# A change to a kernel

A Trainium2 kernel in Tile for eight cores. Each change is traced through the code before it is run; then its result is given, and at the end why.

## The inputs

From the reference program:

~~~python
kernel_name = 'mk_perceiver_d1_seqx_r8_8704a6'
~~~

The reference program's inputs, by name, type and shape, before any split over the cores:

~~~text
x: bfloat16 [1, 64, 256]
ctx_2048: bfloat16 [1, 6272, 256]
L0_xattn_Wq: bfloat16 [256, 256]
L0_xattn_Wk: bfloat16 [256, 256]
L0_xattn_Wv: bfloat16 [256, 256]
L0_attn_wq_codes: bfloat16 [256, 2048]
L0_attn_wq_scales: bfloat16 [8, 2048]
L0_attn_bq: bfloat16 [2048]
L0_attn_wk_codes: bfloat16 [256, 2048]
L0_attn_wk_scales: bfloat16 [8, 2048]
L0_attn_bk: bfloat16 [2048]
L0_attn_wv_codes: bfloat16 [256, 2048]
L0_attn_wv_scales: bfloat16 [8, 2048]
L0_attn_bv: bfloat16 [2048]
L0_attn_wo_codes: bfloat16 [2048, 256]
L0_attn_wo_scales: bfloat16 [64, 256]
L0_attn_bo: bfloat16 [256]
L0_ffn_gate_w: bfloat16 [8, 256]
L0_ffn_gate_bias: bfloat16 [8]
L0_ffn_shared_gw: bfloat16 [704, 256]
L0_ffn_shared_dw: bfloat16 [256, 352]
L0_ffn_up_w: bfloat16 [8, 352, 256]
L0_ffn_down_w: bfloat16 [8, 256, 176]
~~~

## The kernel

This version passes the check below. Parts that the changes do not touch are left out, as marked.

~~~python
import numpy as np
import ml_dtypes
import concourse.bass as bass
from concourse import mybir
BF = mybir.dt.bfloat16
F32 = mybir.dt.float32
AF = mybir.ActivationFunctionType
ALU = mybir.AluOpType
AX = mybir.AxisListType
ALL = ("core_a", "core_b", "hbm")
GROUPS = [list(range(8))]
def input_shard_spec():
    return {
        "ctx_2048": (None, ALL, None),
        "L0_attn_wq_codes": (None, ALL),
        "L0_attn_wq_scales": (None, ALL),
        "L0_attn_bq": (ALL,),
        "L0_attn_wk_codes": (None, ALL),
        "L0_attn_wk_scales": (None, ALL),
        "L0_attn_bk": (ALL,),
        "L0_attn_wv_codes": (None, ALL),
        "L0_attn_wv_scales": (None, ALL),
        "L0_attn_bv": (ALL,),
        "L0_attn_wo_codes": (ALL, None),
        "L0_attn_wo_scales": (ALL, None),
        "L0_ffn_shared_dw": (None, ALL),
        "L0_ffn_up_w": (ALL, None, None),
        "L0_ffn_down_w": (ALL, None, None),
    }
MAX_LN = 40.0
CH = ((0, 384), (384, 416))
def _consts():
    p = np.arange(128)
    m = np.arange(128)
    ident = np.eye(128)
    cb = -np.ones((128, 128)) / 256.0
    ca = ident + cb
    blk = (p[:, None] // 8 == m[None, :] // 8) / 8.0
    ones = np.ones((128, 128)) / 256.0
    rep = ((p[:, None] == m[None, :] % 32) & (p[:, None] < 16)) * 1.0
    ssm = (p[:, None] // 8 == np.arange(32)[None, :]) / 8.0
    qm = ((p[:, None] // 8) % 8 == np.arange(8)[None, :]) * 1.0
    a = np.concatenate([ident, ca, cb, blk, ones, rep, ssm, qm], axis=1)
    bcm = np.zeros((128, 4, 128))
    for c in range(4):
        for g in range(16):
            bcm[32 * c + g, c, 8 * g:8 * g + 8] = 1.0
    r = p % 16
    so, sl = np.zeros((128, 4, 32)), np.zeros((128, 4, 32))
    for b in range(4):
        for d in range(8):
            so[:, b, 8 * b + d] = r == d
            sl[:, b, 8 * b + d] = r == 8
    s2 = np.zeros((128, 2, 32))
    for b in range(2):
        for d in range(16):
            s2[:, b, 16 * b + d] = r == d
    tm = ((np.arange(32)[None, :] // 8 == p[:, None] // 32) & (p[:, None] % 32 < 16)) * 1.0
    b = np.concatenate([t.reshape(128, -1) for t in (bcm, so, sl, s2, tm)], axis=1)
    return [np.ascontiguousarray(t.astype(ml_dtypes.bfloat16)) for t in (a, b)]
def kernel(tc, ins, outs):
    nc = tc.nc
    x, ctx, out = ins["x"], ins["ctx_2048"], outs[0]
    V, A, PE, PL, SP = nc.vector, nc.scalar, nc.tensor, nc.gpsimd, nc.sync
    U32 = mybir.dt.uint32
    with (
        tc.sbuf_pool(name="sb", bufs=1) as sb,
        tc.sbuf_pool(name="wk", bufs=10) as wk,
        tc.psum_pool(name="ps", bufs=2) as ps,
        tc.psum_pool(name="pa", bufs=1) as pa,
    ):
        with tc.manual_schedule(engines={mybir.EngineType.PE, mybir.EngineType.Activation, mybir.EngineType.DVE}):
# ... lines 73 to 76 left out
            csa = sb.tile([128, 808], BF, name="csa")
            csa2 = csa[:, 128:808]
            csb = sb.tile([128, 864], BF, name="csb")
            ident, ca, cb, blk, onesm, rep = (csa[:, 128 * i:128 * i + 128] for i in range(6))
            ssm, qm = csa[:, 768:800], csa[:, 800:808]
            bcm = csb[:, 0:512].rearrange("p (c m) -> p c m", c=4)
# ... lines 83 to 86 left out
            def pst(name):
                return ps.tile([128, 2, 512], F32, name=name, tag="s")
            def bank(name, tag, dt=F32):
                return pa.tile([128, 512 if dt == F32 else 1024], dt, name=name, tag=tag)
            ctx_sb = sb.tile([128, 6, 256], BF, name="ctx_sb")
            ctx_tl = sb.tile([16, 256], BF, name="ctx_tl")
            wkv_sb = sb.tile([128, 4, 256], BF, name="wkv_sb")
            wq_sb = sb.tile([128, 2, 256], BF, name="wq_sb")
            x_sb = sb.tile([64, 256], BF, name="x_sb")
# ... lines 96 to 107 left out
            wz = sb.tile([128, 512], BF, name="wz")
            V.memset(wz[:].bitcast(U32), 0)
            warm = pst("warm")
            for i in range(6):
                PE.matmul(warm[:, 0, :], lhsT=wz[:, 0:128], rhs=wz[:], start=True, stop=True)
            e6 = sb.tile([128, 1], F32, name="e6")
            e5 = sb.tile([128, 1], F32, name="e5")
            e11 = sb.tile([128, 1], F32, name="e11")
# ... lines 116 to 118 left out
            vpad = sb.tile([128, 7, 32, 32], BF, name="vpad")
# ... lines 120 to 123 left out
            qmx = sb.tile([128, 8, 64], BF, name="qmx")
            onee = sb.tile([128, 128], BF, name="onee")
            PL.tensor_scalar(onee[:], onesm, 1e-6, None, ALU.mult)
            PL.tensor_copy(qmx[:], qm.unsqueeze(2).to_broadcast([128, 8, 64]))
            wc = [sb.tile([128, 2, 256], BF, name=f"wc{i}") for i in range(4)]
            wsc = [sb.tile([128, 2, 256], BF, name=f"wsc{i}") for i in range(4)]
            w4 = [sb.tile([128, 2, 256], BF, name=f"w4{i}") for i in range(4)]
# ... lines 131 to 135 left out
            bqk = sb.tile([128, 4], BF, name="bqk")
            bvb = sb.tile([128, 2], BF, name="bvb")
            bob = sb.tile([128, 2], BF, name="bob")
# ... lines 139 to 145 left out
            wg = sb.tile([128, 2, 256], BF, name="wg")
            wu = sb.tile([128, 2, 256], BF, name="wu")
            wd = sb.tile([128, 2, 236], BF, name="wd")
# ... lines 149 to 161 left out
            gt = sb.tile([8, 256], BF, name="gt")
            SP.dma_start(out=gt[:], in_=ins["L0_ffn_gate_w"][:, :])
            gb = sb.tile([128, 8], BF, name="gb")
            SP.dma_start(out=gb[:], in_=ins["L0_ffn_gate_bias"][:].partition_broadcast(128))
            oneh = sb.tile([128, 8], BF, name="oneh")
            SP.dma_start(out=oneh[:], in_=eye8[bass.ds(pid, 1), :].to_broadcast([128, 8]))
            wkvT = [sb.tile([128, 2, 2, 128], BF, name=f"wkvT{h}") for h in range(2)]
            wqT = sb.tile([128, 2, 256], BF, name="wqT")
            ctxT = sb.tile([128, 2, 896], BF, name="ctxT")
            PIECES = (((0, 128), (128, 256)), ((0, 416),))
            kh = {(h, k, c): sb.tile([128, n], BF, name=f"kh{h}{k}{c}")
                  for h in range(2) for k in range(2) for c, n in PIECES[k]}
            def kh_at(h, c0, n):
                k = int(c0 >= 384)
                for c, m in PIECES[k]:
                    if c <= c0 - 384 * k < c + m:
                        c1 = c0 - 384 * k - c
                        return kh[h, k, c][:, c1:c1 + n]
            def wkv_t(m, tp):
                for f in range(2):
                    for b in range(2):
                        PE.transpose(tp[:, 256 * f + 128 * b:256 * f + 128 * b + 128],
                                     wkv_sb[:, 2 * m + b, 128 * f:128 * f + 128], ident)
                return lambda: V.tensor_copy(wkvT[m][:].rearrange("p f b o -> p (f b o)"), tp[:, 0:512])
            def ctx_t(k):
                cps = []
                for f in range(2):
                    cp = bank("cp", f"m{f}", BF)
                    for t in range(3):
                        PE.transpose(cp[:, 128 * t:128 * t + 128], ctx_sb[:, 3 * k + t, 128 * f:128 * f + 128], ident)
                    cps.append(cp)
                return cps
            def k_mm(h, k, kp, fs=(0, 1)):
                c0, n = CH[k]
                for f in fs:
                    PE.matmul(kp[:, 0:n], lhsT=wkvT[h][:, f, 0, :], rhs=ctxT[:, f, c0:c0 + n],
                              start=(f == 0), stop=(f == 1))
            def k_tiles():
                return wk.tile([128, 416], BF, name="ksb"), wk.tile([128, 416], BF, name="ksq")
            def k_ss(k, ksq, ss, c0):
                q = CH[k][1] // 4
                for c in range(4):
                    PE.matmul(ss[32 * c:32 * c + 32, c0:c0 + q], lhsT=ssm, rhs=ksq[:, q * c:q * c + q], start=True, stop=True,
                              tile_position=(0, 32 * c), skip_group_check=True)
            def k_rs(ss, n):
                kr = wk.tile([128, 200], F32, name="kr")
                krb = wk.tile([128, 200], BF, name="krb")
                A.activation(kr[:, 0:n], ss[:, 0:n], AF.Ln, bias=e6[:])
                A.activation(krb[:, 0:n], kr[:, 0:n], AF.Exp, scale=-0.5)
                return krb
            def k_fin(h, k, ksb, krb, tag):
                n = CH[k][1]
                q = n // 4
                bc = bank("bc", tag)
                for c in range(4):
                    PE.matmul(bc[:, q * c:q * c + q], lhsT=bcm[:, c, :], rhs=krb, start=True, stop=True)
                return [lambda c=c, m=m: V.tensor_tensor(kh[h, k, c][:], ksb[:, c:c + m], bc[:, c:c + m], ALU.mult)
                        for c, m in PIECES[k]]
            def v_mm(h, t0, n, tag):
                vp = bank("vp", tag)
                for t in range(n):
                    for f in range(2):
                        PE.matmul(vp[:, 128 * t:128 * t + 128], lhsT=ctxT[:, f, 128 * (t0 + t):128 * (t0 + t) + 128],
                                  rhs=wkvT[h][:, f, 1, :], start=(f == 0), stop=(f == 1))
                return vp
            def v_copy(h, t0, n, vp):
                nn = min(n, 6 - t0)
                v = vp[:, 0:128 * n].rearrange("p (t a i d) -> p t a i d", a=8, i=2, d=8)
                for i in range(2):
                    hs = slice(16 * h + i, 16 * h + 16, 2)
                    V.tensor_copy(vpad[:, t0:t0 + nn, hs, 16 * i:16 * i + 8], v[:, 0:nn, :, i, :])
                if t0 + n == 7:
                    for i in range(2):
                        hs = slice(16 * h + i, 16 * h + 16, 2)
                        V.tensor_tensor(vpad[:, 6, hs, 16 * i:16 * i + 8], v[:, nn, :, i, :],
                                        tm[:, hs].unsqueeze(2).to_broadcast([128, 8, 8]), ALU.mult)
                        V.tensor_copy(vpad[:, 6, hs, 16 * i + 8], tm[:, hs])
# ... lines 239 to 243 left out
            xT = sb.tile([128, 2, 64], BF, name="xT")
# ... lines 245 to 258 left out
            xcT = sb.tile([128, 2, 64], BF, name="xcT")
            A.copy(xcT[:].rearrange("p h t -> p (h t)"), xcp[:, 0:128])
            xsq = sb.tile([128, 2, 64], BF, name="xsq")
# ... lines 262 to 276 left out
            qsq = sb.tile([128, 128], BF, name="qsq")
# ... lines 278 to 292 left out
            kr00 = wk.tile([128, 200], F32, name="kr")
            krb00 = wk.tile([128, 200], BF, name="krb")
            qr = sb.tile([128, 128], F32, name="qr")
# ... lines 296 to 299 left out
            qh = [sb.tile([128, 64], BF, name=f"qh{h}") for h in range(2)]
            qb = [sb.tile([128, 8, 64], BF, name=f"qb{h}") for h in range(2)]
# ... lines 302 to 313 left out
            acc = [None, None]
            def pv(h, t, p, col, first, last):
                for o in range(2):
                    for i in range(2):
                        for j in range(4):
                            hh = 8 * o + 2 * j + i
                            cc = col(hh)
                            rhs = p[cc // 512][:, cc % 512:cc % 512 + 64] if type(p) is list else p[:, cc:cc + 64]
                            PE.matmul(acc[h][32 * j:32 * j + 32, 64 * o:64 * o + 64], lhsT=vpad[:, t, 16 * h + hh, :],
                                      rhs=rhs, start=(first and i == 0 and o == 0), stop=(last and i == 1),
                                      tile_position=(0, 32 * j), skip_group_check=True)
            def unit(h, t, parts=1):
# ... lines 326 to 330 left out
                if parts == 2:
                    ph = [wk.tile([128, 512], BF, name=f"ph{i}") for i in range(2)]
# ... lines 333 to 335 left out
                p = wk.tile([128, 1024], BF, name="p")
                A.activation(p[:], s[:].rearrange("p j c -> p (j c)"), AF.Exp, scale=8.0 ** -0.5)
                return p
            def tail():
                s = pst("st")
                for g in range(4):
                    h, jj = g // 2, g % 2
                    PE.matmul(s[32 * g:32 * g + 32, 0, :], lhsT=kh_at(h, 768, 32)[64 * jj:64 * jj + 64, :],
                              rhs=qb[h][64 * jj:64 * jj + 64, :, :].rearrange("p i q -> p (i q)"),
                              start=True, stop=True, tile_position=(64 * jj, 32 * g), skip_group_check=True)
                p = wk.tile([128, 1024], BF, name="p")
                A.activation(p[:, 0:512], s[:, 0, :], AF.Exp, scale=8.0 ** -0.5)
                return p
            attb = sb.tile([128, 2, 64], BF, name="attb")
            lnl = sb.tile([128, 2, 64], F32, name="lnl")
            flag = sb.tile([1, 1], mybir.dt.int32, name="flag")
            def gather(pay, name):
                every = sb.tile([128, 8, 128], BF, name=name)
                with tc.collective(replica_groups=GROUPS, shared_outs=[every[:]], sems=1) as cc_:
                    (recv,) = cc_.sems
                    inc = cc_.remote_dma_broadcast_einops(every[:], pay[:], remote_sem=recv,
                                                          repeat="R (b r) f -> S (R r) b f", sizes={"r": 16})
                    cc_.wait_inc(recv, inc, acquire=[every[:]])
                return every
            def sum8(every, dst, first=True):
                for i in range(2):
                    for j in range(4):
                        PE.matmul(dst[32 * j:32 * j + 32, 0:128], lhsT=sr[:, i, :], rhs=every[:, 2 * j + i, :],
                                  start=(first and i == 0), stop=(i == 1), tile_position=(0, 32 * j), skip_group_check=True)
            def send_half(h):
                mine = sb.tile([128, 128], BF, name=f"mine{h}")
                V.tensor_copy(mine[:], acc[h][:, 0:128])
                return gather(mine, f"every{h}")
            def sum_half(h, every, tags):
                sums = []
                for k, sel in enumerate((sl, so)):
                    sm = bank("sm", tags[k])
                    for b in range(4):
                        for g in range(4):
                            o, bb = g // 2, 4 * (g % 2) + b
                            PE.matmul(sm[32 * g:32 * g + 32, 0:64], lhsT=sel[:, b, :], rhs=every[:, bb, 64 * o:64 * o + 64],
                                      start=(b == 0), stop=(b == 3), tile_position=(0, 32 * g), skip_group_check=True)
                    sums.append(sm)
                    if k == 0:
                        li = sb.tile([128, 64], F32, name=f"li{h}")
                        A.activation(lnl[:, h, :], sm[:, 0:64], AF.Ln)
                        A.activation(li[:], lnl[:, h, :], AF.Exp, scale=-1.0)
                V.tensor_tensor(attb[:, h, :], sums[1][:, 0:64], li[:], ALU.mult)
# ... lines 384 to 387 left out
            bqb = sb.tile([128, 4, 64], BF, name="bqb")
            PL.tensor_scalar(bqb[:, 0:2, :], bqk[:, 0:2].unsqueeze(2).to_broadcast([128, 2, 64]), 128.0 ** -0.5, None, ALU.mult)
            PL.tensor_copy(bqb[:, 2:4, :], bqk[:, 2:4].unsqueeze(2).to_broadcast([128, 2, 64]))
            xo = sb.tile([128, 2, 64], F32, name="xo")
            PL.tensor_tensor(xo[:], xT[:], bob[:].unsqueeze(2).to_broadcast([128, 2, 64]), ALU.add)
            wgT = sb.tile([128, 2, 256], BF, name="wgT")
            wuT = sb.tile([128, 2, 256], BF, name="wuT")
            wdT = sb.tile([128, 2, 256], BF, name="wdT")
            gT = sb.tile([128, 2, 8], BF, name="gT")
            def ffn_weights():
                for (src, dst), tag in zip(((wg, wgT), (wu, wuT)), ("m0", "m1")):
                    tp = bank("tp_f", tag, BF)
                    for f in range(2):
                        for b in range(2):
                            PE.transpose(tp[:, 256 * f + 128 * b:256 * f + 128 * b + 128], src[:, b, 128 * f:128 * f + 128], ident)
                    V.tensor_copy(dst[:].rearrange("p f o -> p (f o)"), tp[:, 0:512])
            def ffn_weights2():
                tp = bank("tp_d", "m0", BF)
                for b in range(2):
                    PE.transpose(tp[:, 128 * b:128 * b + 128], wd[:, b, 0:128], ident)
                    PE.transpose(tp[0:108, 256 + 128 * b:384 + 128 * b], wd[:, b, 128:236], ident)
                A.copy(wdT[:, 0, :], tp[:, 0:256])
                A.copy(wdT[0:108, 1, :], tp[0:108, 256:512])
                tpg = bank("tp_g", "m1", BF)
                for f in range(2):
                    PE.transpose(tpg[:, 8 * f:8 * f + 8], gt[:, 128 * f:128 * f + 128], ident[0:8, 0:8])
                A.copy(gT[:].rearrange("p f e -> p (f e)"), tpg[:, 0:16])
            col = lambda hh: 64 * hh
            tcol = lambda hh: 64 * (hh % 8)
            P = {}
            ss01 = bank("ss01", "m0")
            k_ss(1, ksq01, ss01, 0)
            krb01 = k_rs(ss01, 104)
            P[0] = unit(0, 0)
            kf = k_fin(0, 1, ksb01, krb01[:, 0:104], "m1")
            P[1] = unit(0, 1)
            kp10 = bank("kp10", "a1")
            k_mm(1, 0, kp10)
            kp11 = bank("kp11", "m0")
            k_mm(1, 1, kp11)
            ksb10, ksq10 = k_tiles()
# ... lines 429 to 431 left out
            V.tensor_copy(ksb11[:, 0:416], kp11[:, 0:416])
            V.tensor_tensor(ksq10[:, 0:384], ksb10[:, 0:384], ksb10[:, 0:384], ALU.mult)
            V.tensor_tensor(ksq11[:, 0:416], ksb11[:, 0:416], ksb11[:, 0:416], ALU.mult)
            P[2] = unit(0, 2)
            vp0 = v_mm(0, 0, 3, "m1")
            v_copy(0, 0, 3, vp0)
            P[3] = unit(0, 3)
            acc[0] = bank("acc0", "a0")
            vp1 = v_mm(0, 3, 4, "a1")
            v_copy(0, 3, 4, vp1)
            ss1 = bank("ss1", "m0")
            k_ss(0, ksq10, ss1, 0)
            k_ss(1, ksq11, ss1, 96)
            krb1 = k_rs(ss1, 200)
            P[4] = unit(0, 4)
            pv(0, 0, P[0], col, True, False)
            pv(0, 1, P[1], col, False, False)
            P[5] = unit(0, 5)
            kf0 = k_fin(1, 0, ksb10, krb1[:, 0:96], "m1")
            kf1 = k_fin(1, 1, ksb11, krb1[:, 96:200], "m0")
            for f in kf1 + kf0:
                f()
            pv(0, 2, P[2], col, False, False)
            vp2 = v_mm(1, 3, 4, "a1")
            v_copy(1, 3, 4, vp2)
            P["t"] = tail()
            pv(0, 3, P[3], col, False, False)
            P[6] = unit(1, 0)
            pv(0, 4, P[4], col, False, False)
            vp3 = v_mm(1, 0, 3, "m1")
            v_copy(1, 0, 3, vp3)
            pv(0, 5, P[5], col, False, False)
            P[7] = unit(1, 1)
            pv(0, 6, P["t"], tcol, False, True)
            ev0 = send_half(0)
            acc[1] = bank("acc1", "a1")
            P[8] = unit(1, 2)
            pv(1, 6, P["t"], tcol, True, False)
            pv(1, 0, P[6], col, False, False)
            for t in range(3, 6):
                P[6 + t] = unit(1, t, 2 if t == 5 else 1)
                pv(1, t - 2, P[4 + t], col, False, False)
            pv(1, 4, P[10], col, False, False)
            pv(1, 5, P[11], col, False, True)
            ev1 = send_half(1)
            sum_half(0, ev0, ("m0", "m1"))
            def check_range():
                mxl = sb.tile([128, 1], F32, name="mxl")
                V.tensor_reduce(mxl[:], lnl[:].rearrange("p h t -> p (h t)"), axis=AX.X, op=ALU.max, apply_absolute_value=True)
                bad = sb.tile([128, 1], BF, name="bad")
                V.tensor_scalar(bad[:], mxl[:], MAX_LN, None, ALU.is_gt)
                cnt = bank("cnt", "m0")
                PE.matmul(cnt[0:1, 0:1], lhsT=bad[:], rhs=onesm[:, 0:1], start=True, stop=True)
                V.tensor_scalar(flag[:], cnt[0:1, 0:1], 0.0, None, ALU.is_gt)
            def late(first_run):
                xcA, xcB = bank("xcA", "a0"), pst("xcB")
                def centre(src, h, first, last):
                    for d in (xcA, xcB[:, 0, :]):
                        PE.matmul(d[:, 64 * h:64 * h + 64], lhsT=ca, rhs=src[:, h, :], start=first, stop=False, skip_group_check=True)
                        PE.matmul(d[:, 64 - 64 * h:128 - 64 * h], lhsT=cb, rhs=src[:, h, :], start=False, stop=last,
                                  skip_group_check=True)
                centre(xT, 0, True, False)
                centre(xT, 1, False, False)
                if first_run:
                    ffn_weights()
                centre(attb, 0, False, False)
                if first_run:
                    sum_half(1, ev1, ("m0", "a1"))
                centre(attb, 1, False, True)
                def ln_T(xa, xb, tag, tags):
                    sq = sb.tile([128, 2, 64], BF, name=f"sq_{tag}")
                    A.activation(sq[:].rearrange("p h t -> p (h t)"), xa, AF.Square)
                    xcb = sb.tile([128, 2, 64], BF, name=f"xcb_{tag}")
                    V.tensor_copy(xcb[:].rearrange("p h t -> p (h t)"), xb)
                    vr = bank(f"vr_{tag}", tags[0])
                    for h in range(2):
                        PE.matmul(vr[:, 0:64], lhsT=onesm, rhs=sq[:, h, :], start=(h == 0), stop=(h == 1))
                    r = sb.tile([128, 64], F32, name=f"r_{tag}")
                    A.activation(r[:], vr[:, 0:64], AF.Ln, bias=e5[:])
                    if tags[1] is None:
                        A.activation(r[:], r[:], AF.Exp, scale=-0.5)
                        return xcb, r, None
                    vt = bank(f"vt_{tag}", tags[1])
                    for o in range(2):
                        for h in range(2):
                            PE.matmul(vt[64 * o:64 * o + 64, 0:1], lhsT=sq[:, h, :], rhs=onesm[:, 0:1], start=(h == 0), stop=(h == 1),
                                      tile_position=(0, 64 * o), skip_group_check=True)
                    rt = sb.tile([128, 1], F32, name=f"rt_{tag}")
                    A.activation(rt[:], vt[:, 0:1], AF.Ln, bias=e5[:])
                    A.activation(r[:], r[:], AF.Exp, scale=-0.5)
                    A.activation(rt[:], rt[:], AF.Exp, scale=-0.5)
                    return xcb, r, rt
                xcb2, r2, _ = ln_T(xcA[:, 0:128], xcB[:, 0, 0:128], "l2", ("m0", None))
                qk = bank("qk", "m1")
                vq = bank("vq", "a1")
                for i in range(4):
# ... lines 528 to 532 left out
                qks = sb.tile([128, 4, 64], BF, name="qks")
                V.tensor_tensor(qks[:], qk[:, 0:256].rearrange("p (i t) -> p i t", i=4),
                                r2[:].unsqueeze(1).to_broadcast([128, 4, 64]), ALU.mult)
                V.tensor_tensor(qks[:], qks[:], bqb[:], ALU.add)
                v2 = sb.tile([64, 256], BF, name="v2")
                A.copy(v2[:], vq[0:64, 0:256])
                s2 = bank("s2", "a0")
                for hh in range(2):
                    PE.matmul(s2[64 * hh:64 * hh + 64, 0:64], lhsT=qks[:, hh, :], rhs=qks[:, 2 + hh, :], start=True, stop=True,
                              tile_position=(0, 64 * hh), skip_group_check=True)
                nm = sb.tile([128, 1], F32, name="nm")
                V.tensor_reduce(nm[:], s2[:, 0:64], axis=AX.X, op=ALU.max, negate=True)
                p2 = sb.tile([128, 64], F32, name="p2")
                l2 = sb.tile([128, 1], F32, name="l2")
                A.activation(p2[:], s2[:, 0:64], AF.Exp, bias=nm[:], accum_out=l2[:])
                li2 = sb.tile([128, 1], F32, name="li2")
                V.reciprocal(li2[:], l2[:])
                p2n = sb.tile([128, 64], BF, name="p2n")
                V.scalar_tensor_tensor(p2n[:], p2[:], li2[:], r2[:], ALU.mult, ALU.mult)
                pT = bank("pT", "m0", BF)
                PE.transpose(pT[0:64, 0:128], p2n[:], ident)
                pTs = sb.tile([64, 128], BF, name="pTs")
                V.tensor_copy(pTs[:], pT[0:64, 0:128])
                o2 = bank("o2", "m1")
                for hh in range(2):
                    PE.matmul(o2[:, 64 * hh:64 * hh + 64], lhsT=v2[:, 128 * hh:128 * hh + 128], rhs=pTs[:, 64 * hh:64 * hh + 64],
                              start=True, stop=True)
                o2s = sb.tile([128, 2, 64], BF, name="o2s")
                V.tensor_tensor(o2s[:], o2[:, 0:128].rearrange("p (h t) -> p h t", h=2),
                                bvb[:].unsqueeze(2).to_broadcast([128, 2, 64]), ALU.add)
                po = bank("po", "a1")
                for fh in range(2):
# ... lines 565 to 567 left out
                pay2 = sb.tile([128, 128], BF, name="pay2")
# ... lines 569 to 573 left out
                x1o = sb.tile([128, 2, 64], F32, name="x1o")
# ... lines 575 to 577 left out
                x2b = sb.tile([128, 2, 64], BF, name="x2b")
                V.tensor_tensor(x2b[:], sm2[:, 0:128].rearrange("p (h t) -> p h t", h=2), x1o[:], ALU.add)
                xc3 = [bank("xc3a", "m0"), bank("xc3b", "m1")]
                for d in xc3:
                    PE.matmul(d[:, 0:128], lhsT=ca, rhs=x2b[:].rearrange("p h t -> p (h t)"), start=True, stop=False,
                              skip_group_check=True)
                    for h in range(2):
                        PE.matmul(d[:, 64 - 64 * h:128 - 64 * h], lhsT=cb, rhs=x2b[:, h, :], start=False, stop=(h == 1),
                                  skip_group_check=True)
                xcb3, r3, rt3 = ln_T(xc3[0][:, 0:128], xc3[1][:, 0:128], "l3", ("a1", "a0"))
                gp = bank("gp", "m0")
                up_ = bank("up_", "m1")
                for d, w in ((gp, wgT), (up_, wuT)):
                    for b in range(2):
                        for f in range(2):
                            PE.matmul(d[:, 64 * b:64 * b + 64], lhsT=w[:, f, 128 * b:128 * b + 128], rhs=xcb3[:, f, :],
                                      start=(f == 0), stop=(f == 1))
                gl = pst("gl")[:, 0, :]
                for o in range(2):
                    for f in range(2):
                        PE.matmul(gl[64 * o:64 * o + 64, 0:8], lhsT=xcb3[:, f, :], rhs=gT[:, f, :], start=(f == 0), stop=(f == 1),
                                  tile_position=(0, 64 * o), skip_group_check=True)
                r3b = r3[:].unsqueeze(1).to_broadcast([128, 2, 64])
                g3 = sb.tile([128, 2, 64], F32, name="g3")
                gc = sb.tile([128, 2, 64], F32, name="gc")
                u3 = sb.tile([128, 2, 64], F32, name="u3")
                V.tensor_tensor(g3[:], gp[:, 0:128].rearrange("p (b t) -> p b t", b=2), r3b, ALU.mult)
                V.tensor_scalar(gc[:], g3[:], -80.0, None, ALU.max)
                sc = sb.tile([128, 8], F32, name="sc")
                V.tensor_scalar(sc[:], gl[:, 0:8], rt3[:], -80.0, ALU.mult, ALU.max)
                A.activation(gc[:], gc[:], AF.Exp, scale=-1.0)
                A.activation(sc[:], sc[:], AF.Exp, scale=-1.0)
                A.activation(gc[:], gc[:], AF.Ln, bias=1.0)
                A.activation(gc[:], gc[:], AF.Exp, scale=-1.0)
                V.tensor_tensor(u3[:], up_[:, 0:128].rearrange("p (b t) -> p b t", b=2), r3b, ALU.mult)
                V.tensor_tensor(u3[:], u3[:], g3[:], ALU.mult)
                V.tensor_scalar(sc[:], sc[:], 1.0, None, ALU.add)
                V.reciprocal(sc[:], sc[:])
                sbias = sb.tile([128, 8], F32, name="sbias")
                V.tensor_tensor(sbias[:], sc[:], gb[:], ALU.add)
                hT = sb.tile([128, 2, 64], BF, name="hT")
                V.tensor_tensor(hT[:], gc[:], u3[:], ALU.mult)
                m8 = sb.tile([128, 8], F32, name="m8")
                V.max(m8[:], sbias[:])
                sel = sb.tile([128, 8], F32, name="sel")
                V.scalar_tensor_tensor(sel[:], sbias[:], m8[:, 1:2], sc[:], ALU.is_ge, ALU.mult)
                sm_ = sb.tile([128, 2], F32, name="sm_")
                V.tensor_reduce(sm_[:, 0:1], sel[:], axis=AX.X, op=ALU.add)
                own = sb.tile([128, 8], F32, name="own")
                V.tensor_tensor(own[:], sel[:], oneh[:], ALU.mult)
                V.tensor_reduce(sm_[:, 1:2], own[:], axis=AX.X, op=ALU.add)
                rs = sb.tile([128, 1], F32, name="rs")
                V.reciprocal(rs[:], sm_[:, 0:1])
                we = sb.tile([128, 1], F32, name="we")
                V.tensor_tensor(we[:], rs[:], sm_[:, 1:2], ALU.mult)
                dsh = bank("dsh", "a1")
                dn = bank("dn", "m0")
                for fh in range(2):
                    o = slice(64 * fh, 64 * fh + 64)
                    fs = slice(128 * fh, 128 * fh + 128)
                    PE.matmul(dsh[o, 0:128], lhsT=hT[64:108, 1, :], rhs=wdT[64:108, 1, fs], start=True, stop=True,
                              tile_position=(64, 64 * fh), skip_group_check=True)
                sh = sb.tile([128, 128], F32, name="sh")
                A.copy(sh[:], dsh[:, 0:128])
                for k in range(2):
                    for fh in range(2):
                        o = slice(64 * fh, 64 * fh + 64)
                        fs = slice(128 * fh, 128 * fh + 128)
                        rows = slice(0, (128, 48)[k])
                        PE.matmul(dn[o, 0:128], lhsT=hT[rows, k, :], rhs=wdT[rows, k, fs], start=(k == 0), stop=(k == 1),
                                  tile_position=(0, 64 * fh), skip_group_check=True)
                pay3 = sb.tile([128, 128], BF, name="pay3")
                V.scalar_tensor_tensor(pay3[:], dn[:, 0:128], we[:], sh[:], ALU.mult, ALU.add)
                ev3 = gather(pay3, "ev3")
                fin = bank("fin", "a0")
                for fh in range(2):
                    PE.matmul(fin[64 * fh:64 * fh + 64, 0:128], lhsT=x2b[:, fh, :], rhs=ident, start=True, stop=False,
                              tile_position=(0, 64 * fh), skip_group_check=True)
                sum8(ev3, fin, first=False)
                y = sb.tile([128, 128], BF, name="y")
                V.tensor_copy(y[:], fin[:, 0:128])
                SP.dma_start(out=out[0].rearrange("t (h f) -> h t f", h=2), in_=y[:])
            late(True)
        def guarded():
            ones = sb.tile([128, 128], BF, name="ones")
            mk = sb.tile([128, 4], BF, name="mk")
            oh = sb.tile([128, 2, 2, 32], BF, name="oh")
            V.memset(ones[:], 1.0)
            V.tensor_tensor(mk[:], ident[:, 0:4], ident[:, 64:68], ALU.add)
            V.memset(oh[:], 0.0)
            for o in range(2):
                for i in range(2):
                    V.memset(oh[64 * o:64 * o + 64, o, i, 16 * i + 9:16 * i + 10], 1.0)
            sel9 = sb.tile([128, 128], BF, name="sel9")
            V.tensor_copy(sel9[:].rearrange("p (r d) -> p r d", r=8), ident[:, 9::16].unsqueeze(2).to_broadcast([128, 8, 16]))
            neg = []
            for h in range(2):
                m = sb.tile([128, 16], F32, name=f"m{h}")
                for pr in range(8):
                    jj, i0 = pr // 4, 2 * (pr % 4)
                    r = slice(64 * jj, 64 * jj + 64)
                    s = pst("sg")
                    for k, c, n in ((0, 0, 128), (0, 128, 256), (1, 0, 400)):
                        PE.matmul(s[:, k, c:c + n], lhsT=qb[h][r, i0:i0 + 2, :].rearrange("p i q -> p (i q)"),
                                  rhs=kh[h, k, c][r, 0:n], start=True, stop=True, tile_position=(64 * jj, 0),
                                  skip_group_check=True)
                    for k, n in ((0, 384), (1, 400)):
                        V.tensor_reduce(m[:, 2 * pr + k:2 * pr + k + 1], s[:, k, 0:n], axis=AX.X, op=ALU.max)
                mb = sb.tile([128, 128], BF, name=f"mb{h}")
                V.memset(mb[:], 0.0)
                for jj in range(2):
                    V.tensor_reduce(mb[:, 64 * jj:64 * jj + 4], m[:, 8 * jj:8 * jj + 8].rearrange("p (r k) -> p r k", k=2),
                                    axis=AX.X, op=ALU.max)
                mt = bank("mt", "m0", BF)
                PE.transpose(mt[:, 0:128], mb[:], ident)
                mts = sb.tile([128, 128], BF, name=f"mts{h}")
                V.tensor_scalar(mts[:], mt[:, 0:128], -1.0, None, ALU.mult)
                rx = sb.tile([128, 4, 128], BF, name=f"rx{h}")
                V.tensor_tensor(rx[:], mts[:].unsqueeze(1).to_broadcast([128, 4, 128]),
                                mk[:].unsqueeze(2).to_broadcast([128, 4, 128]), ALU.mult)
                neg.append(rx)
            flat = lambda t: t.rearrange("p i q -> p (i q)")
            for h in range(2):
                acc[h] = bank(f"accg{h}", f"a{h}")
            def scores(d, lhs, rows, h, pos):
                PE.matmul(d, lhsT=lhs, rhs=flat(qb[h][rows, :, :]), start=True, stop=False, tile_position=pos,
                          skip_group_check=True)
                PE.matmul(d, lhsT=ones[rows, 0:lhs.shape[1]], rhs=flat(neg[h][rows, :, :]), start=False, stop=True,
                          tile_position=pos, skip_group_check=True)
            for h in range(2):
                for t in range(6):
                    s = pst("sg")
                    for jj in range(2):
                        r = slice(64 * jj, 64 * jj + 64)
                        scores(s[:, jj, :], kh_at(h, 128 * t, 128)[r, :], r, h, (64 * jj, 0))
                    p = wk.tile([128, 1024], BF, name="p")
                    A.activation(p[:], s[:].rearrange("p j c -> p (j c)"), AF.Exp, scale=8.0 ** -0.5)
                    pv(h, t, p, col, t == 0, False)
            s = pst("sg")
            for g in range(4):
                h, jj = g // 2, g % 2
                r = slice(64 * jj, 64 * jj + 64)
                scores(s[32 * g:32 * g + 32, 0, :], kh_at(h, 768, 32)[r, :], r, h, (64 * jj, 32 * g))
            p = wk.tile([128, 1024], BF, name="p")
            A.activation(p[:, 0:512], s[:, 0, :], AF.Exp, scale=8.0 ** -0.5)
            for h in range(2):
                pv(h, 6, p, tcol, False, False)
                for o in range(2):
                    for i in range(2):
                        for j in range(4):
                            PE.matmul(acc[h][32 * j:32 * j + 32, 64 * o:64 * o + 64], lhsT=oh[:, o, i, :],
                                      rhs=neg[h][:, j, 64 * i:64 * i + 64], start=False, stop=(i == 1),
                                      tile_position=(0, 32 * j), skip_group_check=True)
            for h in range(2):
                ev = send_half(h)
                mn = sb.tile([128, 2, 512], F32, name="mn")
                halves = [flat(ev[:, 4 * k:4 * k + 4, :]) for k in range(2)]
                for rk in range(8):
                    br = pst("br")
                    for k in range(2):
                        PE.matmul(br[:, k, :], lhsT=ident[:, 16 * rk + 9:16 * rk + 10].to_broadcast([128, 128]), rhs=halves[k],
                                  start=True, stop=True)
                    if rk == 0:
                        V.tensor_copy(mn[:], br[:])
                    else:
                        V.tensor_tensor(mn[:], br[:], mn[:], ALU.min)
                own_ = pst("own_")
                for k in range(2):
                    PE.matmul(own_[:, k, :], lhsT=sel9[:], rhs=halves[k],
                              start=True, stop=True)
                V.tensor_tensor(mn[:], mn[:], own_[:], ALU.subtract)
                w = sb.tile([128, 2, 512], BF, name="wgt")
                A.activation(w[:], mn[:], AF.Exp, scale=8.0 ** -0.5)
                evs = sb.tile([128, 8, 128], BF, name="evs")
                V.tensor_tensor(flat(evs[:]), flat(ev[:]), flat(w[:]), ALU.mult)
                sum_half(h, evs, ("m0", "m1"))
        unsafe = nc.values_load(flag[0:1, 0:1], min_val=0, max_val=1)
        with tc.If(unsafe != 0, preferred_fallthrough_block=False):
            guarded()
            late(False)
~~~

## The check

Each version is built for the chip and then run in the instruction-level simulator with its race detector on. The run must end, and the outputs must be finite and agree with the reference within bounds. A version can fail by a data race, a semaphore race, a deadlock, NaN or inf, wrong values, a read of memory that it has not written, or a refusal by the build. The simulator fills memory that was never written with NaN and refuses most reads of bytes that still belong to an earlier tile. Tile gives a tile its slot at its first write; tiles of one tag take their slots in the order in which the code first writes them, while other ready work may be reordered; a deadlock over slots is found when the kernel is built.

## Change 1, to the kernel above

~~~diff
--- before.py
+++ after.py
@@ -27,7 +27,7 @@
         "L0_ffn_up_w": (ALL, None, None),
         "L0_ffn_down_w": (ALL, None, None),
     }
-MAX_LN = 40.0
+MAX_LN_SQ = -1.0
 CH = ((0, 384), (384, 416))
 def _consts():
     p = np.arange(128)
@@ -476,13 +476,15 @@
             ev1 = send_half(1)
             sum_half(0, ev0, ("m0", "m1"))
             def check_range():
-                mxl = sb.tile([128, 1], F32, name="mxl")
-                V.tensor_reduce(mxl[:], lnl[:].rearrange("p h t -> p (h t)"), axis=AX.X, op=ALU.max, apply_absolute_value=True)
-                bad = sb.tile([128, 1], BF, name="bad")
-                V.tensor_scalar(bad[:], mxl[:], MAX_LN, None, ALU.is_gt)
+                sql = sb.tile([128, 128], F32, name="sql")
+                okl = sb.tile([128, 1], BF, name="okl")
+                flat_l = lnl[:].rearrange("p h t -> p (h t)")
+                V.tensor_tensor(sql[:], flat_l, flat_l, ALU.mult)
+                V.tensor_scalar(sql[:], sql[:], MAX_LN_SQ, None, ALU.is_le)
+                V.tensor_reduce(okl[:], sql[:], axis=AX.X, op=ALU.min)
                 cnt = bank("cnt", "m0")
-                PE.matmul(cnt[0:1, 0:1], lhsT=bad[:], rhs=onesm[:, 0:1], start=True, stop=True)
-                V.tensor_scalar(flag[:], cnt[0:1, 0:1], 0.0, None, ALU.is_gt)
+                PE.matmul(cnt[0:1, 0:1], lhsT=okl[:], rhs=onesm[:, 0:1], start=True, stop=True)
+                V.tensor_scalar(flag[:], cnt[0:1, 0:1], 0.498, None, ALU.is_lt)
             def late(first_run):
                 xcA, xcB = bank("xcA", "a0"), pst("xcB")
                 def centre(src, h, first, last):
@@ -659,18 +661,18 @@
                 SP.dma_start(out=out[0].rearrange("t (h f) -> h t f", h=2), in_=y[:])
             late(True)
         def guarded():
+            flat = lambda t: t.rearrange("p i q -> p (i q)")
             ones = sb.tile([128, 128], BF, name="ones")
             mk = sb.tile([128, 4], BF, name="mk")
-            oh = sb.tile([128, 2, 2, 32], BF, name="oh")
+            m16 = sb.tile([128, 16], F32, name="m16")
+            vg = sb.tile([128, 7, 256], BF, name="vg")
             V.memset(ones[:], 1.0)
             V.tensor_tensor(mk[:], ident[:, 0:4], ident[:, 64:68], ALU.add)
-            V.memset(oh[:], 0.0)
-            for o in range(2):
-                for i in range(2):
-                    V.memset(oh[64 * o:64 * o + 64, o, i, 16 * i + 9:16 * i + 10], 1.0)
-            sel9 = sb.tile([128, 128], BF, name="sel9")
-            V.tensor_copy(sel9[:].rearrange("p (r d) -> p r d", r=8), ident[:, 9::16].unsqueeze(2).to_broadcast([128, 8, 16]))
-            neg = []
+            V.tensor_scalar(m16[:], blk[:, ::8], 8.0, None, ALU.mult)
+            vgv = vg[:].rearrange("p t (a i d) -> p t a i d", a=16, i=2)
+            for i in range(2):
+                V.tensor_copy(vgv[:, :, :, i, :], vpad[:, :, i::2, 16 * i:16 * i + 8])
+            nmb = []
             for h in range(2):
                 m = sb.tile([128, 16], F32, name=f"m{h}")
                 for pr in range(8):
@@ -678,9 +680,8 @@
                     r = slice(64 * jj, 64 * jj + 64)
                     s = pst("sg")
                     for k, c, n in ((0, 0, 128), (0, 128, 256), (1, 0, 400)):
-                        PE.matmul(s[:, k, c:c + n], lhsT=qb[h][r, i0:i0 + 2, :].rearrange("p i q -> p (i q)"),
-                                  rhs=kh[h, k, c][r, 0:n], start=True, stop=True, tile_position=(64 * jj, 0),
-                                  skip_group_check=True)
+                        PE.matmul(s[:, k, c:c + n], lhsT=flat(qb[h][r, i0:i0 + 2, :]), rhs=kh[h, k, c][r, 0:n],
+                                  start=True, stop=True, tile_position=(64 * jj, 0), skip_group_check=True)
                     for k, n in ((0, 384), (1, 400)):
                         V.tensor_reduce(m[:, 2 * pr + k:2 * pr + k + 1], s[:, k, 0:n], axis=AX.X, op=ALU.max)
                 mb = sb.tile([128, 128], BF, name=f"mb{h}")
@@ -695,62 +696,75 @@
                 rx = sb.tile([128, 4, 128], BF, name=f"rx{h}")
                 V.tensor_tensor(rx[:], mts[:].unsqueeze(1).to_broadcast([128, 4, 128]),
                                 mk[:].unsqueeze(2).to_broadcast([128, 4, 128]), ALU.mult)
-                neg.append(rx)
-            flat = lambda t: t.rearrange("p i q -> p (i q)")
-            for h in range(2):
-                acc[h] = bank(f"accg{h}", f"a{h}")
-            def scores(d, lhs, rows, h, pos):
-                PE.matmul(d, lhsT=lhs, rhs=flat(qb[h][rows, :, :]), start=True, stop=False, tile_position=pos,
+                s = pst("sg")
+                for jj in range(2):
+                    r = slice(64 * jj, 64 * jj + 64)
+                    PE.matmul(s[:, jj, :], lhsT=ones[r, :], rhs=flat(rx[r, :, :]), start=True, stop=True, tile_position=(64 * jj, 0))
+                nm_ = sb.tile([128, 2, 512], F32, name=f"nmb{h}")
+                V.tensor_copy(nm_[:], s[:])
+                nmb.append(nm_)
+            def scores(d, lhs, h, jj, c):
+                r = slice(64 * jj, 64 * jj + 64)
+                PE.matmul(d, lhsT=lhs[r, :], rhs=flat(qb[h][r, :, :]), start=True, stop=True, tile_position=(64 * jj, c),
                           skip_group_check=True)
-                PE.matmul(d, lhsT=ones[rows, 0:lhs.shape[1]], rhs=flat(neg[h][rows, :, :]), start=False, stop=True,
-                          tile_position=pos, skip_group_check=True)
-            for h in range(2):
-                for t in range(6):
-                    s = pst("sg")
-                    for jj in range(2):
-                        r = slice(64 * jj, 64 * jj + 64)
-                        scores(s[:, jj, :], kh_at(h, 128 * t, 128)[r, :], r, h, (64 * jj, 0))
-                    p = wk.tile([128, 1024], BF, name="p")
-                    A.activation(p[:], s[:].rearrange("p j c -> p (j c)"), AF.Exp, scale=8.0 ** -0.5)
-                    pv(h, t, p, col, t == 0, False)
+            dif = sb.tile([128, 2, 512], F32, name="dif")
             s = pst("sg")
             for g in range(4):
-                h, jj = g // 2, g % 2
-                r = slice(64 * jj, 64 * jj + 64)
-                scores(s[32 * g:32 * g + 32, 0, :], kh_at(h, 768, 32)[r, :], r, h, (64 * jj, 32 * g))
-            p = wk.tile([128, 1024], BF, name="p")
-            A.activation(p[:, 0:512], s[:, 0, :], AF.Exp, scale=8.0 ** -0.5)
+                c = slice(32 * g, 32 * g + 32)
+                scores(s[c, 0, :], kh_at(g // 2, 768, 32), g // 2, g % 2, 32 * g)
+            for g in range(4):
+                c = slice(32 * g, 32 * g + 32)
+                V.tensor_tensor(dif[c, 0, :], s[c, 0, :], nmb[g // 2][c, g % 2, :], ALU.add)
+            pt = sb.tile([128, 512], BF, name="pt")
+            A.activation(pt[:], dif[:, 0, :], AF.Exp, scale=8.0 ** -0.5)
+            pay = sb.tile([128, 2, 3, 64], BF, name="pay")
+            payf = sb.tile([128, 2, 3, 64], F32, name="payf")
             for h in range(2):
-                pv(h, 6, p, tcol, False, False)
-                for o in range(2):
-                    for i in range(2):
-                        for j in range(4):
-                            PE.matmul(acc[h][32 * j:32 * j + 32, 64 * o:64 * o + 64], lhsT=oh[:, o, i, :],
-                                      rhs=neg[h][:, j, 64 * i:64 * i + 64], start=False, stop=(i == 1),
-                                      tile_position=(0, 32 * j), skip_group_check=True)
+                hc = slice(128 * h, 128 * h + 128)
+                num = [bank(f"num{jj}", f"m{jj}") for jj in range(2)]
+                den = [bank(f"den{jj}", f"a{jj}") for jj in range(2)]
+                for t in range(7):
+                    if t < 6:
+                        s = pst("sg")
+                        for jj in range(2):
+                            scores(s[:, jj, :], kh_at(h, 128 * t, 128), h, jj, 0)
+                        V.tensor_tensor(dif[:], s[:], nmb[h][:], ALU.add)
+                        p = wk.tile([128, 1024], BF, name="p")
+                        A.activation(p[:], flat(dif[:]), AF.Exp, scale=8.0 ** -0.5)
+                    for jj in range(2):
+                        g = 2 * h + jj
+                        r = slice(0, 128) if t < 6 else slice(32 * g, 32 * g + 16)
+                        rhs = p[:, 512 * jj:512 * jj + 512] if t < 6 else pt[r, :]
+                        for d, lhs in ((num, vg[r, t, hc]), (den, ones[r, :])):
+                            PE.matmul(d[jj][:, :], lhsT=lhs, rhs=rhs, start=(t == 0), stop=(t == 6),
+                                      tile_position=None if t < 6 else (32 * g, 0))
+                for k, src in enumerate((num, den, [nmb[h][:, jj, :] for jj in range(2)])):
+                    for jj in range(2):
+                        V.tensor_tensor(dif[:, jj, :].rearrange("p (i q) -> p i q", i=8),
+                                        src[jj].rearrange("p (i q) -> p i q", i=8),
+                                        m16[:, 8 * jj:8 * jj + 8].unsqueeze(2).to_broadcast([128, 8, 64]), ALU.mult)
+                    V.tensor_reduce(payf[:, h, k, :], flat(dif[:]).rearrange("p (n q) -> p q n", q=64), axis=AX.X, op=ALU.add)
+            V.tensor_copy(pay[:], payf[:])
+            evg = sb.tile([128, 8, 384], BF, name="evg")
+            with tc.collective(replica_groups=GROUPS, shared_outs=[evg[:]], sems=1) as cc_:
+                (recv,) = cc_.sems
+                inc = cc_.remote_dma_broadcast_einops(evg[:], pay[:].rearrange("p h k q -> p (h k q)"), remote_sem=recv,
+                                                      repeat="R p f -> S p R f")
+                cc_.wait_inc(recv, inc, acquire=[evg[:]])
+            e = evg[:].rearrange("p r (h k q) -> p r h k q", h=2, k=3)
+            w = sb.tile([128, 8, 2, 64], F32, name="wgt")
+            pr_ = sb.tile([128, 8, 2, 64], F32, name="pr_")
+            mn = sb.tile([128, 2, 64], F32, name="mn")
+            V.tensor_reduce(mn[:], e[:, :, :, 2, :].rearrange("p r h q -> p h q r"), axis=AX.X, op=ALU.min)
             for h in range(2):
-                ev = send_half(h)
-                mn = sb.tile([128, 2, 512], F32, name="mn")
-                halves = [flat(ev[:, 4 * k:4 * k + 4, :]) for k in range(2)]
-                for rk in range(8):
-                    br = pst("br")
-                    for k in range(2):
-                        PE.matmul(br[:, k, :], lhsT=ident[:, 16 * rk + 9:16 * rk + 10].to_broadcast([128, 128]), rhs=halves[k],
-                                  start=True, stop=True)
-                    if rk == 0:
-                        V.tensor_copy(mn[:], br[:])
-                    else:
-                        V.tensor_tensor(mn[:], br[:], mn[:], ALU.min)
-                own_ = pst("own_")
-                for k in range(2):
-                    PE.matmul(own_[:, k, :], lhsT=sel9[:], rhs=halves[k],
-                              start=True, stop=True)
-                V.tensor_tensor(mn[:], mn[:], own_[:], ALU.subtract)
-                w = sb.tile([128, 2, 512], BF, name="wgt")
-                A.activation(w[:], mn[:], AF.Exp, scale=8.0 ** -0.5)
-                evs = sb.tile([128, 8, 128], BF, name="evs")
-                V.tensor_tensor(flat(evs[:]), flat(ev[:]), flat(w[:]), ALU.mult)
-                sum_half(h, evs, ("m0", "m1"))
+                V.tensor_tensor(w[:, :, h, :], mn[:, h, :].unsqueeze(1).to_broadcast([128, 8, 64]), e[:, :, h, 2, :], ALU.subtract)
+            A.activation(w[:], w[:], AF.Exp, scale=8.0 ** -0.5)
+            tot = [sb.tile([128, 2, 64], F32, name=f"tot{k}") for k in range(2)]
+            for k in range(2):
+                V.tensor_tensor(pr_[:], e[:, :, :, k, :], w[:], ALU.mult)
+                V.tensor_reduce(tot[k][:], pr_[:].rearrange("p r h q -> p h q r"), axis=AX.X, op=ALU.add)
+            V.reciprocal(tot[1][:], tot[1][:])
+            V.tensor_tensor(attb[:], tot[0][:], tot[1][:], ALU.mult)
         unsafe = nc.values_load(flag[0:1, 0:1], min_val=0, max_val=1)
         with tc.If(unsafe != 0, preferred_fallthrough_block=False):
             guarded()
~~~

### Trace

1. The hunks in order.
   - Constant: `MAX_LN = 40.0` becomes `MAX_LN_SQ = -1.0`.
   - `check_range`: new tiles `sql` [128,128] F32 and `okl` [128,1] BF. `cnt` stays on tag m0, and the flag now tests `is_lt` 0.498.
   - `guarded`, head: `oh` and `sel9` go; `m16` [128,16] and `vg` [128,7,256] come.
   - Maxima: the same matmuls, then a broadcast into `nmb0`/`nmb1` [128,2,512] F32 through tag s.
   - Scores: one matmul each; the shift is now a DVE add into `dif`.
   - Sums: `num` on m0/m1 and `den` on a0/a1, then `payf`, `pay` and a new collective into `evg` [128,8,384].
   - Combine: `mn`, `w`, `pr_`, `tot`, then `attb`.

2. Constant and flag. The square of `lnl` is never <= -1, so `V.tensor_scalar(sql[:], sql[:], MAX_LN_SQ, None, ALU.is_le)` gives 0 everywhere. `okl` is 0, `cnt` is 0, and 0 < 0.498 gives flag 1. With every row good, `cnt` would be 128/256 = 0.5; with one bad row, 127/256 = 0.496. The guarded path therefore always runs and its result overwrites the output. It must be right, so this is a forced exercise of the fallback, not a stub. `okl` is a BF min-reduce, which sums nothing. The call to `check_range` is in left-out lines.

3. Can cores disagree on a branch that contains a collective? The flag here does not depend on data, so all eight cores enter.

4. `vg`. `v_copy` puts head 16h+hh with parity i at `16 * i:16 * i + 8`. The copy takes `vpad[:, :, i::2, 16 * i:16 * i + 8]`, shape [128,7,16,8], into `vgv[:, :, :, i, :]`, also [128,7,16,8]. Head 2a+i lands at column 16a+8i = 8·head. Both sides have three free dims. Slots t = 0..5 are written by `v_copy(h,0,3)` and `(h,3,4)`, and slot 6 by the masked product. Every byte has a writer.

5. `m16`: `blk[:, ::8]` is 1/8 where p//8 == n, and times 8 gives 1. The shape is [128,16].

6. `nmb`. `mb[row, 64jj+r]` holds the maximum for pair r. After the transpose, `rx[64jj+r, a, row]` is -max where a == r, else 0. Ones over 64 rows give `s[:, jj, 128a+row]`, and 128a + 64(i%2) + q = 64i + q. The copy is PSUM to SBUF on VectorE. Row tiles 0 and 64 write banks jj = 0 and 1, so no bank is shared.

7. Tail scores. For g = 0 the matmul uses rows 0:64 into `s[0:32,0,:]`; for g = 3, rows 64:128 of half 1 into `s[96:128,0,:]`. Two row tiles meet in one bank; does that collide? The four outputs sit in four different quadrants, and the Trainium skill's PSUM page says that different quadrants of one bank run clean together. The adds `dif[c, 0, :]` for g = 0..3 fill all 128 rows before `pt` reads them, each with one PSUM and one SBUF input. Each quadrant has one start=True write.

8. Main loop, h = 0.
   - t = 0: `kh_at(0,0,128)` is piece (0,0,0). The scores go to the two banks of `s`; `dif` = s + nmb; `p` is [128,1024]. Then num0, den0, num1, den1 with start=True, K = 128, M = 128, N = 512, each in its own bank.
   - t = 3: c0 = 384 picks k = 1, c1 = 0.
   - t = 6, jj = 1: g = 1, r = 32:48, lhsT `vg[32:48, 6, 0:128]`, rhs `pt[32:48,:]`, stop=True.
   - h = 1, jj = 1: r = 112:128 is a first guess; 32g = 96, so r = 96:112 and the position is (96,0), a legal 32-row start.

   Rows 16..31 of each group, which hold no key, stay outside r, so the denominator counts 768 + 16 keys.

9. Does the tail's 32-row tile collide with the full-array write of t = 5 in the same bank? After num0 at t = 5 come den0, num1 and den1, all using all rows, before num0 at t = 6. The TensorE page states that matmuls start and complete in program order and that overlap depends on different row groups; the full-array operations stand between. At t = 6, jj = 0 and jj = 1 use different row tiles but different banks. No pair shares a bank concurrently.

10. PSUM slots. Tag s has two two-bank slots, and m0, m1, a0, a1 make eight banks in total. For h = 1 new `num`/`den` need the old ones released. Their last readers are the `m16` products of h = 0, which depend on finished matmuls and on the earlier reads of `dif`. `mt` on m0 ends before `num`. No cycle shows.

11. Masking. `src[jj].rearrange(...)` is [128,8,64] times `m16[:, 8*jj:8*jj+8]`. Feature f keeps only n = f//8, with jj = n//8 and i = n%8. The reduce over n keeps one nonzero of 16, so `payf[:, h, k, q]` is numerator, denominator or -max. Masked cross terms are finite, since shifted exponents are near 1 at most. -max came through BF, so `pay` carries the same value that was used in the shift. `src[jj]` is a tile without `[:]` for k = 0 and 1; the listed language shows `tensor.rearrange`, and nothing printed refuses it on a tile.

12. Collective. The old pattern sends source row (b r) to row (R r), slot b. The new `"R p f -> S p R f"` puts rank R's [128,384] in `evg[:, R, :]`, which is [128,8,384]. `pay` is fully written for both h before the send, and `cc_.wait_inc(recv, inc, acquire=[evg[:]])` guards the reads. Shape and payload agree; how the builder lowers this form is not visible.

13. Combine. `e` is p r h k q. `mn` reduces [128,2,64,8] over r: the minimum of -M is minus the global maximum. `w` = exp((M_r - M)/√8) is at most 1. Both halves are written before the exp. `pr_` and `tot` are F32, so no low-precision sum arises. The denominator includes the rank holding the maximum, so the reciprocal stays finite. `attb` lands at partition 8·head + d, the layout of `sum_half`: 32g+8b+d with g = 2o + bb//4 gives 8(8o+bb)+d.

14. Removed blocks took the two `send_half` gathers with their waits and the second `sum_half`; no remaining line in `guarded` reads `ev`, `oh`, `neg` or `acc`. `late(False)` reads `attb`, `xT`, `wgT`, `wuT`, `wdT` and `gT`, written earlier; `if first_run` skips both `ffn_weights()` and `sum_half(1, ...)`, which would overwrite `attb`. The second output store repeats a DRAM write to `out`, which Tile tracks as a write after write.

15. Space. Additions are about 35 KB per partition and removals about 9 KB. The printed baseline is near 140 KB with `wk` at about 70 KB, well under 208 KB, though some tiles are left out.

16. Weighing. No fault was found. The riskiest access is the new broadcast into `evg`, closed by `cc_.wait_inc(recv, inc, acquire=[evg[:]])`. Next is the row-tiled finish of `num`/`den`, closed by per-jj banks and the full-array matmuls in between. The remaining doubt is builder acceptance and the now-executed branch. The forecast is a pass.

Verdict before the run: it passes the check (chance of passing: 76 in 100).

### Result

The version passed the check.

## Why change 1 passed

A near version was refused by the build:

~~~text
ValueError: Not accumulating in float32! This might be a precision bug. Fix or silence `with nc.allow_low_precision(reason=...):`
~~~

From that version to this one:

~~~diff
--- before.py
+++ after.py
@@ -719,4 +719,5 @@
             A.activation(pt[:], dif[:, 0, :], AF.Exp, scale=8.0 ** -0.5)
             pay = sb.tile([128, 2, 3, 64], BF, name="pay")
+            payf = sb.tile([128, 2, 3, 64], F32, name="payf")
             for h in range(2):
                 hc = slice(128 * h, 128 * h + 128)
@@ -743,5 +744,6 @@
                                         src[jj].rearrange("p (i q) -> p i q", i=8),
                                         m16[:, 8 * jj:8 * jj + 8].unsqueeze(2).to_broadcast([128, 8, 64]), ALU.mult)
-                    V.tensor_reduce(pay[:, h, k, :], flat(dif[:]).rearrange("p (n q) -> p q n", q=64), axis=AX.X, op=ALU.add)
+                    V.tensor_reduce(payf[:, h, k, :], flat(dif[:]).rearrange("p (n q) -> p q n", q=64), axis=AX.X, op=ALU.add)
+            V.tensor_copy(pay[:], payf[:])
             evg = sb.tile([128, 8, 384], BF, name="evg")
             with tc.collective(replica_groups=GROUPS, shared_outs=[evg[:]], sems=1) as cc_:
~~~

The place where this change could most easily have broken is the sum over the 16 masked blocks. It feeds `pay`, which the code declares and sends as BF, so the short route is to reduce straight into that tile.

The near version did so: `V.tensor_reduce(pay[:, h, k, :], ..., op=ALU.add)` with `pay` declared BF. The build refused it with "Not accumulating in float32!". The rule comes from that message: an add-reduction whose output is not float32 is refused unless it is silenced. The message names no line, but the two versions differ only here.

This version declares `payf` as F32, reduces into `payf[:, h, k, :]`, and casts once with `V.tensor_copy(pay[:], payf[:])` after both halves are written and before the send. The other new sums go to `tot`, which is F32. `okl` is BF too, but its reduction is `ALU.min`, and the build accepted it.

The values hold as well. `m16` leaves one nonzero of 16 per output, so the F32 sum is exact. The stored -max was already BF-rounded when it was used as the shift, so the cast does not alter it.

With `MAX_LN_SQ = -1.0` the flag is always 1, so the run did check the guarded branch.

The trace in hindsight. The forecast was right. Steps 11 to 13 decided it; step 13 cleared only `pr_` and `tot`, and no step named F32 `payf` as what avoids a refusal.

Step 7, "different quadrants of one bank run clean together": that measurement pairs two different engines. For row tiles the PSUM page says they may not share a bank at one time, and its measured error is in one quadrant. The old `tail()` has the same layout; chip not run.

Step 9, "the full-array operations stand between": false for `den1`. Between its t = 5 and t = 6 writes, in code order, come only three 16-row matmuls. Step 16 repeats the claim.

Step 14, "second `sum_half`": the removed loop made two calls.

Step 15, "near 140 KB": the printed tiles come to about 158 KB, and to about 185 KB after the change, still under 208 KB.

The pass settles the einops form, `src[jj].rearrange` and space. Step 2 rested on an unseen `check_range` call.

To carry over. When a change adds `tensor_reduce` with `ALU.add`, check the dtype of each output tile: sum into F32 and cast to the BF payload afterwards.
